# A change to a kernel

A Trainium2 kernel in raw Bass. Each change is traced through the code before it is run; then its result is given, and at the end why.

## The inputs

From the reference program:

~~~python
kernel_name = 'mk_conv_preact_d4_conv_nchw128_r4_27c86f'
~~~

The reference program's inputs, by name, type and shape:

~~~text
x: float32 [2, 32, 64, 64]
L0_conv_mean_table: float32 [16, 16, 32]
L0_conv_std_table: float32 [16, 16, 32]
L0_conv_weight: float32 [1, 32, 1, 1]
L0_conv_bias: float32 [1, 32, 1, 1]
L1_conv_gn_weight: float32 [32]
L1_conv_gn_bias: float32 [32]
L1_conv_w1: float32 [64, 32]
L1_conv_b1: float32 [64]
L1_conv_w2: float32 [32, 64]
L1_conv_b2: float32 [32]
L2_conv_ln_w: float32 [32]
L2_conv_ln_b: float32 [32]
L2_conv_W_in: float32 [128, 32]
L2_conv_conv_w: float32 [64, 4]
L2_conv_conv_b: float32 [64]
L2_conv_W_xproj: float32 [34, 64]
L2_conv_W_dt: float32 [64, 2]
L2_conv_b_dt: float32 [64]
L2_conv_A_log: float32 [64, 16]
L2_conv_D: float32 [64]
L2_conv_W_out: float32 [32, 64]
L3_conv_weight: float32 [32, 288]
L3_conv_offset_w: float32 [18, 32, 3, 3]
L3_conv_mask_w: float32 [9, 32, 3, 3]
~~~

## The kernel

This version passes the check below. Parts that the changes do not touch are left out, as marked.

~~~python
import concourse.bass as bass
import numpy as np
from concourse import mybir
from contextlib import ExitStack
F32 = mybir.dt.float32
BF16 = mybir.dt.bfloat16
U32 = mybir.dt.uint32
ALU = mybir.AluOpType
ACT = mybir.ActivationFunctionType
AX = mybir.AxisListType
P = 128
B, C, H, W = 2, 32, 64, 64
L = H * W
HALF = L // 2
BANK = 512
WP = W + 2
DI = 64
DS = 16
PAIRS = DS // 2
CHUNK = 1024
NCHUNK = L // CHUNK
TAPS = 9
SLOTS = 5
GROUPS = L // P
QUARTER = L // 4
GN_EPS = 1e-5
ROUND = 12582912.0
(M_IDENT, M_OWN, M_PRE, M_PAIR, M_CENTER, M_MEAN, M_LAP, M_DOWN, M_UPR, M_UP, M_UP0, M_PICKB) = range(12)
# ... lines 29 to 35 left out
W_ONE = 0
W_TWO = W_ONE + 2 * 128
# ... lines 38 to 40 left out
W_BC = W_INZ + 128
W_DTA = W_BC + 96
W_DTB = W_DTA + 64
W_OUT = W_DTB + 128
W_SUM = W_OUT + 32
W_OFF = W_SUM + 128
W_L3 = W_OFF + 3 * 32
NW = W_L3 + 4 * 32
class Chain:
    def __init__(self, sem):
        self.sem, self.n, self.loop = sem, 0, 0
    def __call__(self, engine, ins):
        ins.then_inc(self.sem, 1)
        self.n += 1
        engine.wait_ge(self.sem, self.loop + self.n)
# ... lines 56 to 60 left out
def build(nc, x, mats, vecs, wts, bic, anchors, base, sel, out):
    ctx = ExitStack()
    with ctx:
# ... lines 64 to 70 left out
        wt = sb("wt", [P, NW])
        PS = ctx.enter_context(nc.psum_tensor("PS", [P, 8, BANK], F32))
        def M(k, rows=slice(0, P), cols=slice(0, P)):
            return mat[rows, k, cols]
# ... lines 75 to 78 left out
        vchain = Chain(sem("dve_own"))
        def banks(first, n, rows=slice(0, P)):
            return PS[rows, first:first + n, :].rearrange("p b n -> p (b n)")
        def tell(engine, ins, signal, n=1):
            ins.then_inc(signal, 1)
            engine.wait_ge(signal, n)
# ... lines 85 to 93 left out
        def gn_bank_stats(v, q, rows=slice(0, P)):
            vchain(v, nc.vector.bn_stats(st6[rows, q, :], X[rows, q * BANK:(q + 1) * BANK]))
        def gn_partition_stats(v, rows=slice(0, P), banks_done=False):
# ... lines 97 to 103 left out
        def variance(v, n, eps, rows=slice(0, P)):
# ... lines 105 to 108 left out
        with ExitStack() as stage:
            bicubic = stage.enter_context(nc.sbuf_tensor("bicubic", [P, HALF], F32))
            patch = stage.enter_context(nc.sbuf_tensor("patch", [64, 2, 32], F32))
            LMS = stage.enter_context(nc.sbuf_tensor("LMS", [P, 2, P], F32))
            D = stage.enter_context(nc.sbuf_tensor("D", [P, 2, 3], F32))
# ... lines 114 to 121 left out
            with nc.Block() as block:
                @block.sync
                def _(sp):
                    for b in range(B):
                        for h in range(2):
                            q = 2 * b + h
                            sp.dma_start(X[32 * q:32 * q + 32, :], x_half[b, h]).then_inc(x_in, 16)
                    sp.dma_start(bicubic[0:64, :], bic).then_inc(bic_in, 16)
                    sp.dma_start(wt[:, :], wts).then_inc(rest_in, 16)
                    sp.wait_ge(rest_in, 16)
# ... lines 132 to 147 left out
                def _(pe):
# ... lines 149 to 151 left out
                    nc.tensor.matmul(PS[:, 0, 2:4], M(M_PRE), S2[:, :], start=True, stop=True).then_inc(totals0, 1)
                    pe.wait_ge(d_ready, 1)
                    for s in range(2):
                        last = nc.tensor.transpose(PS[0:3, 1, s * P:s * P + P], D[:, s, :], ident)
                    last.then_inc(dt_done, 1)
# ... lines 157 to 159 left out
                    for n in range(4):
                        for s in range(2):
                            last = nc.tensor.matmul(PS[:, 4 * s + n, :], LMS[:, s, :], bicubic[:, n * BANK:(n + 1) * BANK],
                                                    start=True, stop=True)
                        last.then_inc(maps_done, 1)
                @block.vector
                def _(v):
# ... lines 167 to 188 left out
                    nc.vector.tensor_tensor(D[:, 0, 2:3], D[:, 0, 2:3], mrs[:, 0:1], ALU.add).then_inc(d_ready, 1)
# ... lines 190 to 192 left out
                    for n in range(4):
                        cols = slice(n * BANK, (n + 1) * BANK)
# ... lines 195 to 199 left out
        with ExitStack() as stage:
# ... lines 201 to 218 left out
            VD = tile("VD", [P, 3, WP])
# ... lines 220 to 236 left out
            BELOW = ((1, WP, -1), (1, W + 1, 0), (0, W + 1, 1))
            def below_product(engine, j):
                lo, hi, dx = BELOW[j]
# ... lines 240 to 247 left out
            with nc.Block() as block:
# ... lines 249 to 273 left out
                def _(v):
# ... lines 275 to 285 left out
                    nc.vector.scalar_tensor_tensor(gn2[:, 1:2], gn2[:, 0:1], gn2[:, 0:1], gn2[:, 2:3],
                                                   ALU.mult, ALU.add).then_inc(S["gn_stats"], 1)
# ... lines 288 to 310 left out
                    for n, j in enumerate((1, 0, 2)):
                        lo, hi, dx = BELOW[j]
# ... lines 313 to 336 left out
                    for dx in (-1, 0, 1):
                        lo, hi = 1 + dx, W + 1 + dx
# ... lines 339 to 343 left out
                    for dx in (-1, 0, 1):
                        lo, hi = 1 + dx, W + 1 + dx
# ... lines 346 to 348 left out
                    for k in range(TAPS):
                        last = nc.vector.memset(rank[:, k, :], float(TAPS - 1 - k))
# ... lines 351 to 366 left out
                    for n, (neighbours, slots) in enumerate(SUMS):
                        if 0 in slots and n:
                            v.wait_ge(S["prod_free"], 1)
                        for k, slot in zip(neighbours, slots):
                            last = weighted(nc.vector, k, slot)
                        if len(slots) > 1:
                            vchain(v, last)
                            last = pair_sum(nc.vector, *slots)
                        last.then_inc(S["prod_ready"], 1)
# ... lines 376 to 379 left out
                    for n in range(4):
                        cols = slice(n * BANK, (n + 1) * BANK)
# ... lines 382 to 389 left out
                def _(act):
# ... lines 391 to 398 left out
                    for j, dst in enumerate((GD, GU)):
                        act.wait_ge(S["shift_done"], j + 1)
# ... lines 401 to 411 left out
                def _(pe):
                    pe.wait_ge(S["stats1"], 1)
                    nc.tensor.matmul(PS[:, 0, 0:2], M(M_OWN), S2[:, :], start=True, stop=True).then_inc(S["totals1"], 1)
                    pe.wait_ge(S["gn_stats"], 1)
                    nc.tensor.matmul(PS[:, 7, 0:2], M(M_PAIR), gn2[:, 0:2], start=True, stop=True).then_inc(S["gn_totals"], 1)
                    pe.wait_ge(S["gr_ready"], 1)
                    flat = GR[:, :, :].rearrange("p x c -> p (x c)")
                    def shift_rows(k):
                        for n in range(5):
                            hi = min((n + 1) * BANK, WP * C)
                            last = nc.tensor.matmul(PS[:, n, 0:hi - n * BANK], M(k), flat[:, n * BANK:hi], start=True, stop=True)
                        last.then_inc(S["shift_done"], 1)
                    shift_rows(M_DOWN)
                    pe.wait_ge(S["lap_in"], 1)
                    nc.tensor.matmul(PS[:, 6, 0:W], M(M_LAP), avg[:, 1:W + 1], start=True, stop=True).then_inc(S["lap_done"], 1)
# ... lines 427 to 429 left out
                    for dx in (-1, 0, 1):
                        o = PS[:, 5, (1 + dx) * W:(2 + dx) * W]
                        nc.tensor.matmul(o, M(M_UP), VD[:, 1 - dx, 1 + dx:1 + dx + W], start=True, stop=False)
                        last = nc.tensor.matmul(o, M(M_UP0), VD[:, 1 + dx, 1:W + 1], start=False, stop=True)
                    last.then_inc(S["dm_done"], 1)
# ... lines 435 to 438 left out
                    nc.tensor.matmul(PS[:, 6, WP:2 * WP], M(M_DOWN), rn[:, 1, :], start=True, stop=True).then_inc(S["rn_shift_done"], 1)
                    pe.wait_ge(S["mmT_ready"], 1)
                    nc.tensor.transpose(PS[0:2, 7, 0:2], mmT[:, :], M(M_IDENT, slice(0, 2), slice(0, 2))).then_inc(S["mmB_done"], 1)
                    pe.wait_ge(S["mmB_ready"], 1)
                    nc.tensor.matmul(PS[:, 7, 0:2], M(M_PICKB, slice(0, B)), mmB[:, :], start=True, stop=True).then_inc(S["rng_done"], 1)
# ... lines 444 to 446 left out
                    for t, slot in enumerate(order):
# ... lines 448 to 451 left out
                        for n in range(4):
                            last = nc.tensor.matmul(PS[:, n, :], ident,
                                                    prod[:, slot, 0:W, :].rearrange("p x c -> p (x c)")[:, n * BANK:(n + 1) * BANK],
                                                    start=(t == 0), stop=(t == len(order) - 1))
                        last.then_inc(S["prod_free"] if t < len(order) - 1 else S["agg_done"], 1)
                    def ffn_out(m):
                        n, r = m // 2, m % 2
                        pe.wait_ge(S["h_ready"], m + 1)
                        last = nc.tensor.matmul(PS[64 * r:64 * r + 64, n, :], wt[:, W_TWO:W_TWO + 64],
                                                hid[:, r, n * BANK:(n + 1) * BANK], start=True, stop=True)
                        if r == 1:
                            last.then_inc(S["f_psum"], 1)
# ... lines 464 to 475 left out
        UZ = sb("UZ", [P, 2 * L])
        u = UZ[:, 0:L]
        zy = UZ[:, L:2 * L]
# ... lines 479 to 486 left out
        def load_tokens(engine, b, h, shifts):
            q = 2 * b + h
            for j in shifts:
                first = h * HALF + 3 - j
                n = min(HALF, L - first)
                engine.dma_start(XN[32 * j:32 * j + 32, b, first:first + n], g[32 * q:32 * q + 32, 0:n]).then_inc(xn_in[b][h], 16)
        with ExitStack() as stage:
            sq = stage.enter_context(nc.sbuf_tensor("ln_sq", [P, HALF], F32))
# ... lines 495 to 498 left out
            with nc.Block() as block:
                @block.sync
                def _(sp):
                    sp.dma_start(selw[:, :], sel).then_inc(S["sel_in"], 16)
                    sp.wait_ge(S["zeroed"], 1)
                    sp.wait_ge(S["xn_ready"], 4)
                    load_tokens(sp, 0, 0, (0, 1))
                @block.tensor
                def _(pe):
                    nc.tensor.matmul(PS[0:DI, 4, 0:P], wt[0:2, W_DTA:W_DTA + DI], wt[0:2, W_DTB:W_DTB + P],
                                     start=True, stop=True).then_inc(S["dt_psum"], 1)
                    pe.wait_ge(S["stats"], 1)
                    nc.tensor.matmul(PS[:, 0, 0:2], M(M_OWN), S2[:, :], start=True, stop=True).then_inc(S["totals"], 1)
                    pe.wait_ge(S["g_ready"], 1)
# ... lines 513 to 521 left out
                def _(act):
                    nc.scalar.activation(negA[:, :], V(V_A, PAIRS), ACT.Exp).then_inc(S["expA_done"], 1)
                    act.wait_ge(S["sqrt_go"], 1)
                    nc.scalar.activation(std[:, 0:1], std[:, 0:1], ACT.Sqrt).then_inc(S["sqrt_done"], 1)
                    part = lambda n: sq[:, n * BANK:(n + 1) * BANK]
                    for n in range(4):
                        act.wait_ge(S["centered"], n + 1)
                        nc.scalar.activation(part(n), PS[:, n, :], ACT.Square).then_inc(S["squared"], 1)
                    for n in range(4):
                        act.wait_ge(S["var_done"], n + 1)
                        nc.scalar.activation(part(n), PS[:, 4 + n, :], ACT.Ln, bias=V(V_EPS)).then_inc(S["std_done"], 1)
                    for n in range(4):
                        act.wait_ge(S["std_done"], n + 1)
                        nc.scalar.activation(part(n), part(n), ACT.Exp, scale=-0.5).then_inc(S["rstd_done"], 1)
                    act.wait_ge(S["zeroed"], 1)
# ... lines 537 to 539 left out
                def _(v):
                    gn_partition_stats(v, banks_done=True).then_inc(S["stats"], 1)
                    v.wait_ge(S["totals"], 1)
                    vchain(v, nc.vector.tensor_copy(tot[:, 0:2], PS[:, 0, 0:2]))
                    variance(v, 1, GN_EPS).then_inc(S["sqrt_go"], 1)
                    v.wait_ge(S["sqrt_done"], 1)
                    vchain(v, nc.vector.reciprocal(rstd[:, 0:1], std[:, 0:1]))
                    vchain(v, nc.vector.scalar_tensor_tensor(nmrs[:, :], tot[:, 0:1], -1.0, rstd[:, 0:1], ALU.mult, ALU.mult))
                    tell(v, nc.vector.tensor_scalar(g[:, :], X[:, :], rstd[:, 0:1], nmrs[:, :], ALU.mult, ALU.add), S["g_ready"])
# ... lines 549 to 559 left out
                    for n in range(4):
                        cols = slice(n * BANK, (n + 1) * BANK)
                        v.wait_ge(S["rstd_done"], n + 1)
                        vchain(v, nc.vector.tensor_tensor(g[:, cols], PS[:, n, :], sq[:, cols], ALU.mult))
                        tell(v, nc.vector.tensor_scalar(g[:, cols], g[:, cols], V(V_LNW), V(V_LNB), ALU.mult, ALU.add), S["xn_ready"], n + 1)
# ... lines 565 to 574 left out
        parts = sb("parts", [96, L], BF16)
        prime = sb("prime", [P, 16])
        carry = sb("carry", [P, PAIRS])
        pr = {n: sem("proj_" + n) for n in ("xc_psum", "z_psum", "u_done", "z_done", "dt_psum", "v_ready", "bc_psum",
                                            "hi_done", "r_read", "clamp_done", "exp_done", "log_done", "mid_done", "parts_ready", "delta_ready")}
        sc = {n: sem("scan_" + n) for n in ("b_psum", "c_psum", "b_used", "exp_done", "h_done", "hc_done", "y_done", "y_used",
# ... lines 581 to 587 stand in the diff
        GLEN = (H + 2) * W
        G3s = [sb("G3", [96, GLEN])[:, :], UZ[0:96, 0:GLEN]]
        tabs = [t.rearrange("p (x k c) -> p x k c", k=4, c=C)
                for t in (chunk_buffer(0, 8), XN[:, :, :].rearrange("p b n -> p (b n)"))]
        temps = [XN[:, 0, :], scratch]
        tables = [nc.dram_tensor(f"corner_table_{b}", (L, 4 * C), F32, kind="Internal").ap() for b in range(B)]
        idx_all = sb("idx_all", [P, (B * GROUPS + SLOTS) * TAPS], U32)
        idx_slot = sb("idx_slot", [P, SLOTS, TAPS], U32)
        coef = sb("coef", [P, B * GROUPS, TAPS, 4])
        got = sb("got", [P, SLOTS, TAPS, 4, C])
# ... lines 598 to 602 left out
        prodg = sb("prodg", [P, TAPS, 4, C])
# ... lines 604 to 612 left out
        def group_weigh(v, G, slot, uses):
# ... lines 614 to 628 left out
            nc.vector.tensor_tensor(colg[:, 3 * P:3 * P + 3 * C].rearrange("p (t c) -> p t c", c=C),
                                    prodg[:, 6:9, 0, :], prodg[:, 6:9, 1, :], ALU.add).then_inc(l3["sum_done"], 1)
        def group_transpose(pe, G):
            pe.wait_ge(l3["sum_done"], G + 1)
            pe.wait_ge(l3["t_read"], G + 1)
            for r in range(4):
                last = nc.tensor.transpose(PS[:, 6, r * P:r * P + P], colg[:, r * P:r * P + P], ident)
            last.then_inc(l3["t_psum"], 1)
        def group_copy(act, G):
            act.wait_ge(l3["t_psum"], G + 2)
            act.wait_ge(l3["o_psum"], G + 1)
# ... lines 640 to 642 left out
        def group_multiply(pe, b, G, g):
# ... lines 644 to 648 left out
            nc.tensor.matmul(PS[0:C, 7, 0:P], M(M_IDENT, slice(0, 96), slice(0, C)), group_pixels(G3s[b], g),
                             start=False, stop=True).then_inc(l3["o_psum"], 1)
        def group_out(act, b, G, g):
            act.wait_ge(l3["o_psum"], G + 2)
# ... lines 653 to 666 left out
        def scalar_turn(act, G):
            if G >= 2:
                b = (G - 2) // GROUPS
                group_out(act, b, G - 2, G - 2 - b * GROUPS)
            if 1 <= G < B * GROUPS + 1:
# ... lines 672 to 675 left out
        def vector_turn(v, G):
            if G < B * GROUPS:
                group_weigh(v, G, G % SLOTS, G // SLOTS)
        def nothing(k):
            pass
        def project_delta(v, b, c):
            cols = bass.ds(c * CHUNK, CHUNK)
            v.wait_ge(pr["v_ready"], c + (4 * b + 1))
            v.wait_ge(pr["log_done"], c + (4 * b + 1))
# ... lines 685 to 691 stand in the diff
                if n % 4 == 0:
                    pe.wait_ge(xn_in[b][n // 4], 16 * 4)
                if n >= 2:
                    pe.wait_ge(pr["z_done"], 8 * b + n - 1)
                nc.tensor.matmul(PS[:, n % 2, :], wx[:, :], XN[:, b, cols], start=True, stop=True).then_inc(pr["xc_psum"], 1)
                nc.tensor.matmul(PS[:, 2 + n % 2, :], wt[:, W_INZ:W_INZ + P], XN[:, b, cols],
                                 start=True, stop=True).then_inc(pr["z_psum"], 1)
            def delta(c):
# ... lines 700 to 702 left out
                for n in range(2):
                    last = nc.tensor.matmul(PS[:, 4 + n, :], wdt[:, :], u[:, (2 * c + n) * BANK:(2 * c + n + 1) * BANK],
                                            start=True, stop=True)
                last.then_inc(pr["dt_psum"], 1)
            def b_and_c(c):
# ... lines 708 to 711 left out
                for n in range(2):
                    last = nc.tensor.matmul(PS[0:96, 2 * (c % 2) + n, :], wt[:, W_BC:W_BC + 96],
                                            u[:, (2 * c + n) * BANK:(2 * c + n + 1) * BANK], start=True, stop=True)
                last.then_inc(pr["bc_psum"], 1)
# ... lines 716 to 727 left out
        def project_scalar(act, b, between=nothing):
            def gated(n):
                k = 8 * b + n
                cols = slice(n * BANK, (n + 1) * BANK)
                act.wait_ge(pr["xc_psum"], k + 1)
                nc.scalar.activation(u[:, cols], PS[:, n % 2, :], ACT.Silu, bias=V(V_CB)).then_inc(pr["u_done"], 1)
                act.wait_ge(pr["z_psum"], k + 1)
                nc.scalar.activation(zy[:, cols], PS[:, 2 + n % 2, :], ACT.Silu).then_inc(pr["z_done"], 1)
# ... lines 736 to 742 left out
            def exp(c):
                act.wait_ge(pr["clamp_done"], 4 * b + c + 1)
                cols = slice(c * CHUNK, (c + 1) * CHUNK)
                nc.scalar.activation(log_tmps[b][:, cols], log_tmps[b][:, cols], ACT.Exp).then_inc(pr["exp_done"], 1)
            def log(c):
                act.wait_ge(pr["exp_done"], 4 * b + c + 1)
                cols = slice(c * CHUNK, (c + 1) * CHUNK)
                nc.scalar.activation(log_tmps[b][:, cols], log_tmps[b][:, cols], ACT.Ln, bias=1.0).then_inc(pr["log_done"], 1)
            for n in range(4):
                gated(n)
            between(0)
# ... lines 754 to 756 left out
            between(1)
            middle(0), high(2), exp(3), middle(1), log(0)
            between(2)
            high(3), middle(2), log(1), log(2), middle(3), log(3)
            between(3)
        def project_vector(v, b, between=nothing):
            def preactivation(c):
# ... lines 764 to 770 stand in the diff
                v.wait_ge(pr["hi_done"], 4 * b + c + 1)
                if c >= 2:
                    v.wait_ge(pr["mid_done"], 4 * b + c - 1)
                    v.wait_ge(pr["parts_ready"], 4 * b + c - 1)
                nc.vector.tensor_tensor(resid(c)[0:DI, :], banks(2 * (c % 2), 2, slice(0, DI)),
                                        parts[0:DI, c * CHUNK:(c + 1) * CHUNK], ALU.subtract).then_inc(pr["r_read"], 1)
            def low(c):
                rows = parts[0:32, c * CHUNK:(c + 1) * CHUNK]
                v.wait_ge(pr["mid_done"], 4 * b + c + 1)
                nc.vector.tensor_tensor(rows, resid(c)[0:32, :], rows, ALU.subtract).then_inc(pr["parts_ready"], 1)
            preactivation(0)
            between(0)
            preactivation(1), preactivation(2), left(0), preactivation(3), left(1)
            between(1)
            low(0), left(2), low(1)
            between(2)
# ... lines 787 to 796 left out
        def broadcast(pe, i, j, which, first, waited):
# ... lines 798 to 800 left out
            for n in range(2):
                last = nc.tensor.matmul(PS[:, first + n, :], selb[:, which, j, :],
                                        parts[:, bass.ds(i * CHUNK + n * BANK, BANK)], start=True, stop=True)
            last.then_inc(sc["c_psum" if which else "b_psum"], 1)
        def start_y(pe, i, c):
            pe.wait_ge(sc["y_used"], c + 1)
# ... lines 807 to 809 left out
        def add_states(pe, c, j):
            pe.wait_ge(sc["hc_done"], c * PAIRS + (j + 2))
            for n in range(2):
                last = nc.tensor.matmul(PS[:, 4 + n, :], wt[:, W_SUM:W_SUM + P], dBC[:, j % 2, n * BANK:(n + 1) * BANK],
                                        start=False, stop=(j == PAIRS - 1))
            last.then_inc(sc["y_done"], 1)
        def scan_tensor(pe, i, c, between=nothing, ends=False):
# ... lines 817 to 828 left out
        def scan_scalar(act, i, c, between=nothing):
# ... lines 830 to 837 left out
        def gate(v, tok, c):
            v.wait_ge(sc["y_done"], c * PAIRS + (PAIRS + 2))
            nc.vector.tensor_tensor(zy[:, tok], banks(4, 2), zy[:, tok], ALU.mult).then_inc(sc["y_used"], 1)
        def scan_vector(v, i, c, between=nothing):
            tok = bass.ds(i * CHUNK, CHUNK)
            vchain(v, nc.vector.tensor_tensor(du, dl[:, tok], u[:, tok], ALU.mult))
            for j in range(PAIRS):
                s = c * PAIRS + j
                v.wait_ge(sc["b_psum"], s + 1)
                tell(v, nc.vector.tensor_tensor(banks(0, 2), du, banks(0, 2), ALU.mult), sc["b_used"], s + 2)
                v.wait_ge(sc["exp_done"], s + 1)
                v.wait_ge(sc["hc_done"], s + 1)
                tell(v, nc.vector.tensor_tensor_scan(hs, dA[:, j % 2, :], banks(0, 2), carry[:, j:j + 1], ALU.mult, ALU.add),
# ... lines 851 to 854 left out
                nc.vector.tensor_tensor(dBC[:, j % 2, :], hs, banks(2, 2), ALU.mult).then_inc(sc["hc_done"], 1)
                if j in TURN_AFTER:
                    between(TURN_AFTER.index(j))
            gate(v, tok, c)
        LAST = NCHUNK * PAIRS
        def helped_tensor(pe, c):
            for j in range(PAIRS):
                s = c * PAIRS + j
                if s + 1 < LAST:
                    broadcast(pe, c, j + 1, 1, 2, (sc["hc_done"], s + 2))
                if j == 0:
                    start_y(pe, c, c)
# ... lines 867 to 872 stand in the diff
            nc.scalar.activation(Bs[s % 2], banks(0, 2), ACT.Copy).then_inc(sc["b_used"], 1)
        def helped_scalar(act, c):
            act.wait_ge(pr["delta_ready"], c + 1)
            for j in range(PAIRS):
                s = c * PAIRS + j
                act.wait_ge(sc["h_done"], s + 2)
                nc.scalar.activation(banks(6, 2), dl[:, c * CHUNK:(c + 1) * CHUNK], ACT.Exp,
                                     scale=negA[:, j:j + 1]).then_inc(sc["exp_done"], 1)
                if s + 2 < LAST:
                    copy_b(act, s + 2)
        def helped_gpsimd(pool, c):
            pool.wait_ge(sc["du_done"], c + 1)
            for j in range(PAIRS):
                s = c * PAIRS + j
                pool.wait_ge(sc["b_used"], s + 2)
                pool.wait_ge(sc["h_done"], s + 1)
                nc.gpsimd.tensor_tensor(dBu[j % 2], dus[c % 2], Bs[j % 2], ALU.mult).then_inc(sc["dbu_done"], 1)
        def helped_du(v, c):
            v.wait_ge(pr["delta_ready"], c + 1)
            if c >= 2:
                v.wait_ge(sc["dbu_done"], (c - 1) * PAIRS + 2)
            nc.vector.tensor_tensor(dus[c % 2], dl[:, c * CHUNK:(c + 1) * CHUNK], u[:, c * CHUNK:(c + 1) * CHUNK],
                                    ALU.mult).then_inc(sc["du_done"], 1)
        def helped_vector(v, c):
            for j in range(PAIRS):
                s = c * PAIRS + j
                v.wait_ge(sc["dbu_done"], s + 3)
                v.wait_ge(sc["exp_done"], s + 1)
                v.wait_ge(sc["hc_done"], s + 1)
                tell(v, nc.vector.tensor_tensor_scan(hs, banks(6, 2), dBu[j % 2], carry[:, j:j + 1], ALU.mult, ALU.add),
                     sc["h_done"], s + 3)
                nc.vector.tensor_copy(carry[:, j:j + 1], hs[:, CHUNK - 1:CHUNK])
                if j == 0 and c:
                    gate(v, slice((c - 1) * CHUNK, c * CHUNK), c - 1)
                v.wait_ge(sc["c_psum"], s + 1)
                v.wait_ge(sc["y_done"], s + 1)
                nc.vector.tensor_tensor(dBC[:, j % 2, :], hs, banks(2, 2), ALU.mult).then_inc(sc["hc_done"], 1)
                if j == 2 and c + 1 < NCHUNK:
                    project_delta(v, 0, c + 1)
# ... lines 912 to 939 stand in the diff
            g4 = temp(0, HALF)
            bases, yx, corner0 = (temp(HALF + 2 * n * k, 2 * n).rearrange("p (g k) -> p g k", k=2 * TAPS) for k in range(3))
            msk = temp(HALF + 6 * n, n).rearrange("p (g k) -> p g k", k=TAPS)
# ... lines 943 to 972 stand in the diff
                for n in range(2):
                    for q in range(4):
                        for dy in range(3):
# ... lines 976 to 987 stand in the diff
                                         ACT.Copy).then_inc(l3["below_in"], 1)
                between(0)
                between(1)
                act.wait_ge(l3["mask_in"], b + 1)
                nc.scalar.activation(msk, msk, ACT.Exp, scale=-1.0).then_inc(l3["mask_exp"], 1)
                between(2)
            def vector(v, between=nothing):
                vchain(v, nc.vector.memset(G3[:, 0:W], 0.0))
                tell(v, nc.vector.memset(G3[:, GLEN - W:GLEN], 0.0), l3["zeroed"], b + 1)
                gn_partition_stats(v, rows, banks_done=True).then_inc(l3["stats"], 1)
                v.wait_ge(l3["totals"], b + 1)
                vchain(v, nc.vector.tensor_copy(tot[rows, 0:2], PS[rows, 0, 0:2]))
                variance(v, 1, GN_EPS, rows).then_inc(l3["sqrt_go"], 1)
                v.wait_ge(l3["sqrt_done"], b + 1)
                vchain(v, nc.vector.reciprocal(rstd[rows, 0:1], std[rows, 0:1]))
# ... lines 1003 to 1033 stand in the diff
                vchain(v, nc.vector.scalar_tensor_tensor(flat, flat, -1.0, flat, ALU.mult, ALU.min))
                vchain(v, nc.vector.tensor_scalar(flat, flat, 1.0, 0.0, ALU.add, ALU.max))
                v.wait_ge(l3["mask_exp"], b + 1)
                vchain(v, nc.vector.tensor_scalar(msk, msk, 1.0, None, ALU.add))
                vchain(v, nc.vector.reciprocal(msk, msk))
                for r in range(2):
                    vchain(v, nc.vector.tensor_tensor(cm[:, r, :, :], hat[:, r, :, 0::2], msk, ALU.mult))
                    for s in range(2):
                        vchain(v, nc.vector.tensor_tensor(coef[:, gs, :, 2 * r + s], cm[:, r, :, :], hat[:, s, :, 1::2], ALU.mult))
                between(2)
# ... lines 1044 to 1048 left out
        IN_PREPARE = IN_SCAN + NCHUNK * TURNS
        REST = GROUPS + 2
        assert TURNS == SLOTS and (B * GROUPS - REST) % SLOTS == 0
        EARLY = 28
        with nc.Block() as block:
            @block.sync
            def _(sp):
                load_tokens(sp, 0, 1, range(4))
                for h in range(2):
                    load_tokens(sp, 1, h, range(4))
                for b in range(B):
                    prep[b][0](sp)
                for b in range(B):
                    for first, last in ((0, EARLY), (EARLY, GROUPS)):
                        sp.wait_ge(l3["o_read"], GROUPS * b + last + 1)
                        to, source = (t.rearrange("c (q n) -> c q n", q=4)[:, :, 32 * first:32 * last]
                                      for t in (out[b].rearrange("c y x -> c (y x)"), G3s[b][0:C, 0:L]))
                        sp.dma_start(to, source).then_inc(l3["out_dma"], 16)
                sp.wait_ge(l3["out_dma"], 16 * 2 * B)
            @block.gpsimd
            def _(pool):
                for c in range(NCHUNK):
# ... lines 1071 to 1078 stand in the diff
                    with nc.gpsimd.Fori(0, turns) as i:
                        for k in range(SLOTS):
                            slot = (first + k) % SLOTS
                            group_gather(pool, b, i * SLOTS + (first + SLOTS + k), slot, idx_slot[:, slot, :])
                    for G in range(first + SLOTS * (turns + 1), first + GROUPS):
                        group_gather(pool, b, G, G % SLOTS, idx_slot[:, G % SLOTS, :])
            @block.tensor
            def _(pe):
# ... lines 1087 to 1090 left out
                broadcast(pe, 0, 1, 0, 0, (sc["b_used"], 2))
                broadcast(pe, 0, 0, 1, 2, None)
                broadcast(pe, 0, 2, 0, 0, (sc["b_used"], 3))
                for c in range(NCHUNK):
# ... lines 1095 to 1115 left out
            def _(act):
# ... lines 1117 to 1130 left out
                with nc.scalar.Fori(0, (B * GROUPS - REST) // SLOTS) as i:
                    for k in range(SLOTS):
                        scalar_turn_in_loop(act, 1, i * SLOTS + (REST + k), i * SLOTS + (REST - GROUPS + k))
                scalar_turn(act, B * GROUPS)
                scalar_turn(act, B * GROUPS + 1)
            @block.vector
            def _(v):
                nc.vector.memset(idx_all[:, GROUPS * TAPS:], 0)
                nc.vector.memset(colg[:, :], 0.0)
                for k, (signal, n) in enumerate((
                        (sc["h_done"], 2), (sc["hc_done"], 1), (sc["y_done"], 2), (sc["y_used"], 1), (sc["b_used"], 1),
                        (sc["dbu_done"], 2),
                        (l3["prod_done"], SLOTS), (l3["t_psum"], 1), (l3["t_read"], 1), (l3["o_psum"], 1), (l3["o_read"], 1))):
                    nc.vector.memset(prime[:, k:k + 1], 0.0).then_inc(signal, n)
                vchain(v, nc.vector.memset(carry[:, :], 0.0))
                project_vector(v, 0)
# ... lines 1147 to 1153 stand in the diff
                v.wait_ge(pr["delta_ready"], 8)
                v.wait_ge(pr["parts_ready"], 8)
                with nc.vector.Fori(0, NCHUNK) as i:
                    vchain.enter(i, 1)
                    def turn(k):
                        G = i * TURNS + (IN_SCAN + k)
# ... lines 1160 to 1166 stand in the diff
                with nc.vector.Fori(0, (B * GROUPS - REST) // SLOTS) as i:
                    for k in range(SLOTS):
                        G = i * SLOTS + (REST + k)
                        group_weigh(v, G, (REST + k) % SLOTS, i + (REST + k) // SLOTS)
def _square_constants():
    m = np.zeros((NMAT, P, P), np.float32)
    i = np.arange(P)
    m[M_IDENT] = np.eye(P)
    same_channel = i[:, None] % C == i[None, :] % C
    m[M_OWN] = 0.5 * (same_channel & (i[:, None] // 64 == i[None, :] // 64))
    m[M_PRE] = 0.5 * (same_channel & (i[:, None] // 64 == 1))
    same_quadrant = i[:, None] // C == i[None, :] // C
    m[M_PAIR] = 0.5 * (same_quadrant & (i[:, None] // 2 == i[None, :] // 2))
    m[M_MEAN] = same_quadrant / C
    m[M_CENTER] = m[M_IDENT] - m[M_MEAN]
    for b in range(B):
        for y in range(H):
# ... lines 1184 to 1209 left out
def _bicubic_rows():
# ... lines 1211 to 1214 left out
    rows = np.zeros((64, HALF), np.float32)
    for h in range(2):
        part = k[:, h * HALF:(h + 1) * HALF]
        rows[h] = part[replaced]
        rows[32 + 16 * h:48 + 16 * h] = part
        rows[32 + 16 * h + replaced] = 0.0
    rows[2] = 1.0
# ... lines 1222 to 1232 left out
    for part in range(3):
# ... lines 1234 to 1238 left out
def kernel(**inputs):
# ... lines 1240 to 1256 left out
    for q in range(4):
        r = q % 2
        first = W_ONE + 128 * (q // 2) + 64 * r
# ... lines 1260 to 1268 left out
    for part in range(3):
# ... lines 1270 to 1279 left out
    l3 = a["L3_conv_weight"].reshape(C, C, TAPS).transpose(2, 1, 0)
# ... lines 1281 to 1295 left out
~~~

## The check

Each version is built for the chip and then run in the instruction-level simulator with its race detector on. The run must end, and the outputs must be finite and agree with the reference within bounds. A version can fail by a data race, a semaphore race, a deadlock, NaN or inf, wrong values, a read of memory that it has not written, or a refusal by the build. The simulator fills memory that was never written with NaN and refuses most reads of bytes that still belong to an earlier tile. The race detector takes semaphore waits and drains, with what follows from them, as order. Queue order serves between TensorE's matmuls and transposes, except in the row-tile case below; on another engine it does not order a compute instruction's write after an earlier compute instruction's read, whatever the distance. It also counts as data races, when nothing orders them, two engines on one PSUM bank and 32-partition quadrant, reads included; two matmuls from different row tiles of one tiling mode into one bank and quadrant; and two Pool instructions in which different Q7 cores both read or both write the same 16 partitions, the cores being counted from each operand's start partition. A wait on an engine's compute instruction covers its earlier compute instructions. Most reads of SBUF or PSUM bytes last written under another tensor's name are refused, padding included.

## Change 1, to the kernel above

~~~diff
--- before.py
+++ after.py
@@ -581,7 +581,7 @@
                                             "dbu_done", "du_done",
                                             "o_psum")}
         l3 = {n: sem("l3_" + n) for n in (
-            "stats", "totals", "sqrt_go", "sqrt_done", "g_ready", "corner_ready", "shift_done", "below_in", "below_ready", "table_in",
+            "stats", "totals", "sqrt_go", "sqrt_done", "g_ready", "corner_ready", "right_ready", "shift_done", "below_in", "below_ready", "table_in",
             "zeroed", "g3_in", "g3_ready", "off_psum", "mask_in", "mask_exp", "base_in", "resid_in",
             "idx_ready", "prod_done", "rows_done", "sum_done", "t_psum", "t_read", "o_psum", "o_read", "out_dma")}
         gathered = [sem(f"gathered{k}") for k in range(SLOTS)]
@@ -685,7 +685,8 @@
             nc.vector.tensor_tensor(dl[:, cols], dl[:, cols], log_tmps[b][:, cols], ALU.add).then_inc(pr["delta_ready"], 1)
         def project_tensor(pe, b, between=nothing):
             if b == 1:
-                pe.wait_ge(l3["below_ready"], 1)
+                pe.wait_ge(l3["below_in"], 4)
+                pe.wait_ge(l3["below_ready"], 4)
                 pe.wait_ge(l3["mask_in"], 1)
             def tokens(n):
                 cols = slice(n * BANK, (n + 1) * BANK)
@@ -764,7 +765,7 @@
                 cols = slice(c * CHUNK, (c + 1) * CHUNK)
                 v.wait_ge(pr["dt_psum"], 4 * b + c + 1)
                 if b == 1 and c == 0:
-                    v.wait_ge(l3["table_in"], 16)
+                    v.wait_ge(l3["table_in"], 32)
                 nc.vector.tensor_scalar(log_tmps[b][:, cols], banks(4, 2), V(V_BDT), 20.0, ALU.add, ALU.min).then_inc(pr["clamp_done"], 1)
                 nc.vector.tensor_scalar(dl[:, cols], banks(4, 2), bdt20[:, :], 0.0, ALU.add, ALU.max).then_inc(pr["v_ready"], 1)
             def left(c):
@@ -867,6 +868,8 @@
                 add_states(pe, c, j)
                 if s + 3 < LAST:
                     broadcast(pe, c, j + 3, 0, 0, (sc["b_used"], s + 4))
+                if c == NCHUNK - 1 and j in (5, 6):
+                    output_first(pe, j - 5)
         def copy_b(act, s):
             act.wait_ge(sc["dbu_done"], s + 1)
             act.wait_ge(sc["b_psum"], s + 1)
@@ -912,28 +915,37 @@
                 if j == 4 and c + 1 < NCHUNK:
                     helped_du(v, c + 1)
             if c == NCHUNK - 1:
+                output_vector(v, 0, (0, 1))
                 gate(v, slice(c * CHUNK, (c + 1) * CHUNK), c)
+        def output_half(pe, b, h, n):
+            q = 2 * b + h
+            last = nc.tensor.matmul(PS[32 * q:32 * q + 32, n, :], wt[:, W_OUT:W_OUT + C],
+                                    zy[:, h * HALF + n * BANK:h * HALF + (n + 1) * BANK], start=True, stop=True)
+            if h == 1:
+                last.then_inc(sc["o_psum"], 1)
+        def output_first(pe, n):
+            pe.wait_ge(sc["b_used"], LAST + 1)
+            pe.wait_ge(sc["y_used"], NCHUNK)
+            for h in range(2):
+                output_half(pe, 0, h, n)
         def output_tensor(pe, b):
-            for h, n in ((0, 0), (0, 1), (0, 2), (0, 3), (1, 0), (1, 1), (1, 2), (1, 3)):
-                if (h, n) == (0, 0):
-                    pe.wait_ge(sc["hc_done"], NCHUNK * PAIRS * (b + 1) + 1)
-                if (h, n) == (1, 2):
+            pe.wait_ge(sc["hc_done"], LAST * (b + 1) + 1)
+            for n in range(2 - 2 * b, 4):
+                output_half(pe, b, 0, n)
+            for n in range(2 - 2 * b, 4):
+                if n == 2:
                     pe.wait_ge(sc["y_used"], NCHUNK * (b + 1) + 1)
-                q = 2 * b + h
-                last = nc.tensor.matmul(PS[32 * q:32 * q + 32, n, :], wt[:, W_OUT:W_OUT + C],
-                                        zy[:, h * HALF + n * BANK:h * HALF + (n + 1) * BANK], start=True, stop=True)
-                if h == 1:
-                    last.then_inc(sc["o_psum"], 1)
-        def output_vector(v, b):
+                output_half(pe, b, 1, n)
+        def output_vector(v, b, banks_of):
             rows = slice(64 * b, 64 * b + 64)
-            for n in range(4):
+            for n in banks_of:
                 cols = slice(n * BANK, (n + 1) * BANK)
                 v.wait_ge(sc["o_psum"], 4 * b + n + 1)
                 vchain(v, nc.vector.tensor_tensor(X[rows, cols], X[rows, cols], PS[rows, n, :], ALU.add))
                 gn_bank_stats(v, n, rows)
         def prepare(b):
             rows = slice(64 * b, 64 * b + 64)
-            n = GROUPS * TAPS
+            n = n_idx = GROUPS * TAPS
             G3, tab = G3s[b], tabs[b]
             def temp(first, count):
                 return temps[b][:, first:first + count]
@@ -943,30 +955,33 @@
             om = scratch[:, 8 * CHUNK:9 * CHUNK].rearrange("p (g k) -> p g k", k=32)
             hat = temp(0, 4 * n).rearrange("p (r g k) -> p r g k", r=2, k=2 * TAPS)
             cm = temp(4 * n, 2 * n).rearrange("p (r g k) -> p r g k", r=2, k=TAPS)
+            def load_image(engine, h):
+                for j in range(3):
+                    first = W + h * HALF - (j - 1)
+                    engine.dma_start(G3[32 * j:32 * j + 32, first:first + HALF],
+                                     g4[64 * b + 32 * h:64 * b + 32 * h + 32, :]).then_inc(l3["g3_in"], 16)
             def sync(sp):
                 sp.wait_ge(l3["zeroed"], b + 1)
                 sp.dma_start(bases.rearrange("p g k -> p (g k)"), base).then_inc(l3["base_in"], 16)
                 sp.wait_ge(l3["g_ready"], b + 1)
-                for h in range(2):
-                    for j in range(3):
-                        first = W + h * HALF - (j - 1)
-                        sp.dma_start(G3[32 * j:32 * j + 32, first:first + HALF],
-                                     g4[64 * b + 32 * h:64 * b + 32 * h + 32, :]).then_inc(l3["g3_in"], 16)
-                sp.wait_ge(l3["corner_ready"], b + 1)
-                sp.wait_ge(l3["below_ready"], b + 1)
-                sp.dma_start(tables[b].rearrange("(y x) n -> y (x n)", y=H),
-                             tab[rows, :, :, :].rearrange("p x k c -> p (x k c)")).then_inc(l3["table_in"], 16)
-                sp.wait_ge(l3["off_psum"], b + 1)
+                load_image(sp, 0)
+                for k, (first, last) in enumerate(((0, W // 2 - 1), (W // 2 - 1, W))):
+                    sp.wait_ge(l3["right_ready"], 2 * b + k + 1)
+                    sp.wait_ge(l3["below_in"], 4 * b + 2 * k + 2)
+                    sp.wait_ge(l3["below_ready"], 4 * b + 2 * k + 2)
+                    sp.dma_start(tables[b].rearrange("(y x) n -> y x n", y=H)[:, first:last, :].rearrange("y x n -> y (x n)"),
+                                 tab[rows, first:last, :, :].rearrange("p x k c -> p (x k c)")).then_inc(l3["table_in"], 16)
+                sp.wait_ge(l3["off_psum"], 2 * b + 2)
                 for h in range(2):
                     q = 2 * b + h
                     sp.dma_start(G3[0:C, h * HALF:(h + 1) * HALF], X[32 * q:32 * q + 32, :]).then_inc(l3["resid_in"], 16)
-                sp.wait_ge(l3["table_in"], 16 * (b + 1))
+                sp.wait_ge(l3["table_in"], 32 * (b + 1))
             def tensor(pe, between=nothing):
                 pe.wait_ge(l3["stats"], b + 1)
                 nc.tensor.matmul(PS[rows, 0, 0:2], M(M_OWN, rows, rows), S2[rows, :], start=True, stop=True).then_inc(l3["totals"], 1)
-                pe.wait_ge(l3["corner_ready"], b + 1)
                 for n in range(4):
-                    nc.tensor.matmul(PS[rows, n, :], M(M_DOWN, cols=rows), tab[:, 16 * n:16 * n + 16, 0, :],
+                    pe.wait_ge(l3["corner_ready"], 4 * b + n + 1)
+                    nc.tensor.matmul(PS[rows, n, :], M(M_DOWN, rows, rows), tab[rows, 16 * n:16 * n + 16, 0, :],
                                      start=True, stop=True).then_inc(l3["shift_done"], 1)
                 between(0)
                 pe.wait_ge(l3["g3_ready"], b + 1)
@@ -976,12 +991,15 @@
                             first = q * QUARTER + n * BANK + dy * W
                             last = nc.tensor.matmul(PS[32 * q:32 * q + 32, 4 + n, :], wt[0:96, W_OFF + 32 * dy:W_OFF + 32 * dy + 32],
                                                     G3[:, first:first + BANK], start=(dy == 0), stop=(dy == 2))
-                last.then_inc(l3["off_psum"], 1)
+                    last.then_inc(l3["off_psum"], 1)
                 between(1)
                 between(2)
             def scalar(act, between=nothing):
                 act.wait_ge(l3["sqrt_go"], b + 1)
                 nc.scalar.activation(std[rows, 0:1], std[rows, 0:1], ACT.Sqrt).then_inc(l3["sqrt_done"], 1)
+                act.wait_ge(l3["zeroed"], b + 1)
+                act.wait_ge(l3["g_ready"], b + 1)
+                load_image(act, 1)
                 for n in range(4):
                     act.wait_ge(l3["shift_done"], 4 * b + n + 1)
                     nc.scalar.activation(tab[rows, 16 * n:16 * n + 16, 2, :], PS[rows, n, :].rearrange("p (x c) -> p x c", c=C),
@@ -1003,31 +1021,48 @@
                 vchain(v, nc.vector.scalar_tensor_tensor(nmrs[rows, :], tot[rows, 0:1], -1.0, rstd[rows, 0:1], ALU.mult, ALU.mult))
                 tell(v, nc.vector.tensor_scalar(g4[rows, :], X[rows, :], rstd[rows, 0:1], nmrs[rows, :], ALU.mult, ALU.add),
                      l3["g_ready"], b + 1)
-                vchain(v, nc.vector.memset(tab[rows, W - 1, 1::2, :], 0.0))
-                vchain(v, nc.vector.memset(tab[64 - 64 * b:P - 64 * b, :, 0, :], 0.0))
-                vchain(v, nc.vector.transpose(tab[rows, :, 0, :], g4[rows, :].rearrange("p (y x) -> p x y", x=W)))
-                tell(v, nc.vector.tensor_copy(tab[rows, 0:W - 1, 1, :], tab[rows, 1:W, 0, :]), l3["corner_ready"], b + 1)
-                between(0)
+                for n in range(4):
+                    xs = slice(16 * n, 16 * n + 16)
+                    nc.vector.transpose(tab[rows, xs, 0, :], g4[rows, :].rearrange("p (y x) -> p x y", x=W)[:, xs, :]
+                                        ).then_inc(l3["corner_ready"], 1)
+                nc.vector.memset(tab[rows, W - 1, 1::2, :], 0.0)
+                v.wait_ge(l3["corner_ready"], 4 * b + 2)
+                nc.vector.tensor_copy(tab[rows, 0:W // 2 - 1, 1, :], tab[rows, 1:W // 2, 0, :]).then_inc(l3["right_ready"], 1)
+                v.wait_ge(l3["corner_ready"], 4 * b + 4)
+                nc.vector.tensor_copy(tab[rows, W // 2 - 1:W - 1, 1, :], tab[rows, W // 2:W, 0, :]).then_inc(l3["right_ready"], 1)
+                for n in range(4):
+                    lo, hi = max(16 * n, 1), 16 * n + 16
+                    v.wait_ge(l3["below_in"], 4 * b + n + 1)
+                    nc.vector.tensor_copy(tab[rows, lo - 1:hi - 1, 3, :],
+                                          PS[rows, n, (lo - 16 * n) * C:].rearrange("p (x c) -> p x c", c=C)
+                                          ).then_inc(l3["below_ready"], 1)
                 cols = G3.rearrange("p (y x) -> p y x", x=W)
                 v.wait_ge(l3["g3_in"], 96 * (b + 1))
                 vchain(v, nc.vector.memset(cols[0:32, :, 0], 0.0))
                 tell(v, nc.vector.memset(cols[64:96, :, W - 1], 0.0), l3["g3_ready"], b + 1)
-                v.wait_ge(l3["below_in"], 4 * b + 4)
-                nc.vector.tensor_copy(tab[rows, 0:W - 1, 3, :], tab[rows, 1:W, 2, :]).then_inc(l3["below_ready"], 1)
+                between(0)
                 v.wait_ge(l3["base_in"], 16 * (b + 1))
-                v.wait_ge(l3["off_psum"], b + 1)
-                vchain(v, nc.vector.transpose(om.rearrange("p g k -> p (g k)"), banks(4, 2)))
-                vchain(v, nc.vector.tensor_tensor(yx, om[:, :, 0:18], bases, ALU.add))
+                gs = slice(b * GROUPS, (b + 1) * GROUPS)
+                def positions(half):
+                    part = slice(16 * half, 16 * half + 16)
+                    v.wait_ge(l3["off_psum"], 2 * b + half + 1)
+                    vchain(v, nc.vector.transpose(om[:, part, :].rearrange("p g k -> p (g k)"), PS[:, 4 + half, :]))
+                    vchain(v, nc.vector.tensor_tensor(yx[:, part, :], om[:, part, 0:18], bases[:, part, :], ALU.add))
+                def corners(half):
+                    part = slice(16 * half, 16 * half + 16)
+                    vchain(v, nc.vector.tensor_scalar(corner0[:, part, :], yx[:, part, :], 0.5, 0.0, ALU.subtract, ALU.max))
+                    vchain(v, nc.vector.tensor_scalar(corner0[:, part, :], corner0[:, part, :], float(H - 2), ROUND, ALU.min, ALU.add))
+                    vchain(v, nc.vector.tensor_scalar(corner0[:, part, :], corner0[:, part, :], ROUND, None, ALU.subtract))
+                    vchain(v, nc.vector.scalar_tensor_tensor(
+                        idx_all[:, b * n_idx:(b + 1) * n_idx].rearrange("p (g k) -> p g k", k=TAPS)[:, part, :],
+                        corner0[:, part, 0::2], float(W), corner0[:, part, 1::2], ALU.mult, ALU.add))
+                    nc.vector.memset(prime[:, 12 + 2 * b + half:13 + 2 * b + half], 0.0).then_inc(l3["idx_ready"], 1)
+                positions(0)
+                corners(0)
+                positions(1)
                 tell(v, nc.vector.tensor_copy(msk, om[:, :, 18:27]), l3["mask_in"], b + 1)
                 between(1)
-                vchain(v, nc.vector.tensor_scalar(corner0, yx, 0.5, 0.0, ALU.subtract, ALU.max))
-                vchain(v, nc.vector.tensor_scalar(corner0, corner0, float(H - 2), ROUND, ALU.min, ALU.add))
-                vchain(v, nc.vector.tensor_scalar(corner0, corner0, ROUND, None, ALU.subtract))
-                gs = slice(b * GROUPS, (b + 1) * GROUPS)
-                vchain(v, nc.vector.scalar_tensor_tensor(
-                    idx_all[:, b * n:(b + 1) * n].rearrange("p (g k) -> p g k", k=TAPS),
-                    corner0[:, :, 0::2], float(W), corner0[:, :, 1::2], ALU.mult, ALU.add))
-                nc.vector.memset(prime[:, 12 + b:13 + b], 0.0).then_inc(l3["idx_ready"], 1)
+                corners(1)
                 vchain(v, nc.vector.tensor_tensor(hat[:, 0, :, :], yx, corner0, ALU.subtract))
                 vchain(v, nc.vector.tensor_scalar(hat[:, 1, :, :], hat[:, 0, :, :], 1.0, None, ALU.subtract))
                 flat = hat.rearrange("p r g k -> p (r g k)")
@@ -1071,8 +1106,8 @@
                     helped_gpsimd(pool, c)
                 for b in range(B):
                     first = b * GROUPS
-                    pool.wait_ge(l3["table_in"], 16 * (b + 1))
-                    pool.wait_ge(l3["idx_ready"], b + 1)
+                    pool.wait_ge(l3["table_in"], 32 * (b + 1))
+                    pool.wait_ge(l3["idx_ready"], 2 * b + 1)
                     for G in range(first, first + SLOTS):
                         group_gather(pool, b, G, G % SLOTS, idx_all[:, G * TAPS:(G + 1) * TAPS])
                     turns = GROUPS // SLOTS - 1
@@ -1147,7 +1182,7 @@
                 v.wait_ge(pr["parts_ready"], 4)
                 for c in range(NCHUNK):
                     helped_vector(v, c)
-                output_vector(v, 0)
+                output_vector(v, 0, (2, 3))
                 prep[0][3](v)
                 project_vector(v, 1, lambda k: vector_turn(v, k))
                 vchain(v, nc.vector.memset(carry[:, :], 0.0))
@@ -1160,7 +1195,7 @@
                         group_weigh(v, G, (IN_SCAN + k) % SLOTS, i + (IN_SCAN + k) // SLOTS)
                     scan_vector(v, i, i + NCHUNK, turn)
                 vchain.leave(NCHUNK)
-                output_vector(v, 1)
+                output_vector(v, 1, range(4))
                 prep[1][3](v, lambda k: vector_turn(v, IN_PREPARE + k))
                 for G in range(IN_PREPARE + 3, REST):
                     vector_turn(v, G)
~~~

### Trace

1. The hunks, in order.
- `l3` gains `right_ready`.
- `project_tensor`, b == 1: waits `below_in` 4 and `below_ready` 4.
- `preactivation`: `table_in` 32.
- `helped_tensor`: `output_first` at c = 3, j = 5, 6 (PSUM banks 0, 1).
- `helped_vector` calls `output_vector(v, 0, (0, 1))`; `output_tensor` is split into halves; `n_idx` is added.
- `sync`: `load_image` for h = 0 only, two table DMAs on `table_in`, `off_psum` 2b+2; `tensor`: a wait per quarter, `M(M_DOWN, rows, rows)`.
- `off_psum` increments once per n; ScalarE issues `load_image(act, 1)`.
- `vector`: four transposes, two slot-1 copies, four slot-3 copies from PSUM banks 0 to 3; `positions` and `corners` per half; `prime` columns 12 to 15.
- Pool: `table_in` 32(b+1), `idx_ready` 2b+1.
- The `output_vector` calls take bank lists.

2. Can `output_first` overwrite banks 0, 1 too early? LAST = 32. `b_used` is primed to 1 and `copy_b(act, s)` adds one, so 33 means the copy for s = 31 has read banks 0, 1. That copy is issued in step s = 29 and needs `h_done` 31, `dbu_done` 32 and `b_psum` 32. Broadcast 31 is issued at s = 28, before j = 5. `h_done` 31 is scan 28; `dbu_done` 32 is product 29, which needs `b_used` 31 and `h_done` 30. None needs TensorE work after j = 5, so there is no cycle.

3. Is `zy` gated? `y_used` is primed to 1, so 4 means gates 0, 1, 2 are done. For n = 0, 1 the columns are 0..1024 (chunk 0) and 2048..3072 (chunk 2). Both are covered. In `output_tensor(pe, 0)`, n runs over 2, 3: h = 0 reads chunk 1 into banks 2, 3 after `hc_done` 33, the last read of `banks(2, 2)`; h = 1 reads chunk 3 after `y_used` 5. `o_psum` counts 1, 2 from `output_first` and 3, 4 afterwards, matching `4 * b + n + 1`. For b = 1, `range(0, 4)` reproduces the old order, with counts 5 to 8.

4. `output_vector(v, 0, (0, 1))` reads banks 0, 1 while TensorE writes 2 to 5. It precedes `gate` for chunk 3, and `o_psum` 2 does not depend on that gate. The banks are disjoint.

5. Corner table on VectorE, b = 0. Transposes raise `corner_ready` to 1..4. The first copy reads x = 1..31 of slot 0 after count 2; the second reads 32..63 after count 4. `memset(tab[rows, W - 1, 1::2, :])` carries no increment, but x = 63 belongs to the second table DMA, which waits `right_ready` 2, a later VectorE instruction. The matmul now reads only `rows`, so the removed memset of the other half has no reader left.

6. Slot-3 copies. n = 0: lo = 1, hi = 16, x = 0..14 from columns 32..512, 15 × 32 on both sides. n = 1: x = 15..30; n = 3: x = 47..62. Each waits `below_in` n+1, so ScalarE has left bank n, and no two engines share it. The first table DMA covers x = 0..30: slot 1 from `right_ready` 1, slot 2 from `below_in` 2, slot 3 from `below_ready` 2. The second waits 2, 4, 4. Coverage is complete.

7. `table_in` and `g3_in`. Two DMAs share `table_in`, but every wait is at the full 32 or 64. Batch 1's first table DMA is issued after `sp.wait_ge(l3["table_in"], 32)`. `g3_in` receives 3 × 16 from SP and 3 × 16 from ScalarE, waited at 96 and 192. ScalarE waits `zeroed` and `g_ready` first, as SP does. The h = 0 and h = 1 ranges in one row block meet at W + 2048 − (j − 1) without overlap. `hat` overwrites `g4` after `g3_in` 96 and after the `corner_ready` waits on VectorE.

8. Offsets. `off_psum` reaches 1 after bank 4 and 2 after bank 5. `positions(0)` reads bank 4 while TensorE writes bank 5. `om[:, part, :]` is 16 × 32 = 512 columns, one bank. `mask_in` follows both transposes, so `project_tensor` for b = 1 still finds banks 4, 5 free. The loop `for n in range(4)` rebinds `n` inside `vector`, and the index slice uses `n_idx` = 288 instead; `hat`, `cm` and `temp` slices were formed earlier. `prime` columns are 12, 13, 14, 15 of 16, clear of the primed columns 0 to 10.

9. Indices against the gathers. `idx_ready` counts 1, 2 for b = 0 and 3, 4 for b = 1. Pool waits 2b+1, which covers groups 0..15 only. The first five gathers read groups 0..4 directly. Is a later group's index read before `corners(1)` writes it? Each later gather reuses a slot, and `prod_done` is primed to SLOTS, which points to a wait on `group_weigh` of the group five earlier. For b = 0, `prep[0][3](v)` has no turns, and the first `group_weigh` comes in `project_vector(v, 1, ...)`, after `corners(1)` and many `vchain` waits. The body of `group_gather` and the writer of `idx_slot` are left out.

10. For b = 1, first = 32, and group 48 is the first of the second half. Its gather would follow the weighing of group 43. REST = 34 and `for G in range(IN_PREPARE + 3, REST)` show that the turns inside `prep[1][3]` lie below group 34. Group 43 is weighed in the final loop, after `corners(1)`. A fill of `idx_slot` five groups ahead reaches at most group 38 during those turns, inside the first half, written before `between(1)`. The turn `between(0)` precedes `positions(0)`, as it did before the change.

11. Does moving `between(0)` later on VectorE block TensorE? TensorE runs `between(0)` after the shift matmuls and before waiting `g3_ready`. VectorE now signals `g3_ready` before its turn G = IN_PREPARE, whose `sum_done` is needed by `group_transpose(pe, G)`. VectorE reaches that turn after `below_in` 8 and `g3_in` 192, both issued by ScalarE before its own `between(0)` and dependent only on the shift matmuls. So the turn is reached whichever group TensorE waits for, and no cycle forms.

12. Banks 0 to 3 after the slot-3 copies. For b = 0 the next writer is `project_tensor` for b = 1, which waits `below_ready` 4. For b = 1 the printed later TensorE writes go to banks 4 to 7. The matmul with `rows` 64..127 matches `M(M_OWN, rows, rows)` in position; in bank 0 it follows `corner_ready`, which follows `totals`, and earlier output matmuls are ordered through `o_psum` and `stats`.

13. Weighing. No printed line yields a certain fault. The riskiest new access is Pool's read of second-half indices under `idx_ready` 2b+1, expected to be closed by slot reuse behind `prod_done`, whose increments come after `corners(1)`. Next is `output_first` in banks 0, 1, closed by `pe.wait_ge(sc["b_used"], LAST + 1)`. The forecast is a pass, with a data race the likeliest alternative.

Verdict before the run: it passes the check (chance of passing: 72 in 100).

### Result

The version passed the check. It also gave the right result on a Trainium2 chip.

## Why change 1 passed

A near version failed with a data race:

~~~text
PsumBankConflict: PSUM bank conflict (core 0): Activation READ(PS) and the earlier DVE READ(PS) both use PSUM bank 0, partitions 0-31, and nothing orders them: the earlier instruction is DVE instruction #351 and engine Activation is only synchronized with DVE instructions through #344.
Prior Instruction I-3928 : DVE TensorCopy wait:S[l3_shift_done]>=1 out=[dt.float32@scratch_set+96:[[9216, 64], [128, 15], [1, 32]]] in=[dt.float32@PS_set+32:[[4096, 64], [1, 480]]]  update:S[l3_below_ready]++1
[cut]
~~~

From that version to this one:

~~~diff
--- before.py
+++ after.py
@@ -1033,5 +1033,5 @@
                 for n in range(4):
                     lo, hi = max(16 * n, 1), 16 * n + 16
-                    v.wait_ge(l3["shift_done"], 4 * b + n + 1)
+                    v.wait_ge(l3["below_in"], 4 * b + n + 1)
                     nc.vector.tensor_copy(tab[rows, lo - 1:hi - 1, 3, :],
                                           PS[rows, n, (lo - 16 * n) * C:].rearrange("p (x c) -> p x c", c=C)
~~~

Change 1 gives PSUM banks 0 to 3 a second reader. ScalarE copies `PS[rows, n, :]` into slot 2 of `tab`, and the new VectorE `tensor_copy` reads `PS[rows, n, (lo - 16 * n) * C:]` into slot 3. The rule comes from the check and from the Trainium skill, "PSUM — Partial Sum Buffer": two engines on one bank and quadrant collide, reads against reads included, and colliding readers mostly get wrong data.

The line that holds it is `v.wait_ge(l3["below_in"], 4 * b + n + 1)`. ScalarE's copy raises `below_in` on completion, so VectorE enters bank n only after ScalarE has left it.

The near version waited on `shift_done`, which orders each reader after the matmul but not against the other. Its message shows this: I-3928 waits `l3_shift_done` >= 1, reads 480 elements from offset 32 (15 × 32, so n = 0, lo = 1) and updates `l3_below_ready`. The message cuts off the ScalarE instruction; it is likely the slot-2 copy for n = 0, which waits on the same count. Before the change, slot 3 was copied from SBUF slot 2, so VectorE made no such PSUM read. The near version on a chip: not run.

The trace in hindsight. Step 6 decided it: "Each waits `below_in` n+1, so ScalarE has left bank n". Step 13 ranked Pool's index reads and `output_first` as riskiest and omitted this access, where the near version broke.

Step 11 is false in one detail. It says `g3_in` 192 is issued by ScalarE and depends only on the shift matmuls, but SP issues three of each batch's six image DMAs with `load_image(sp, 0)`, as step 7 counts, and both engines wait on `zeroed` and `g_ready` for them. Its conclusion stands, since VectorE raises both of those before that turn.

Steps 9 and 10 rested on the left-out `group_gather`, `group_weigh` waits and `idx_slot` writer; step 11 on left-out turn bodies; step 12 on printed TensorE writes alone. The pass settles these doubts for the checked run: no race on second-half indices under `idx_ready` 2b+1, and no cycle from the moved `between(0)`. The correct chip result agrees, without showing every schedule.

To carry over. When a copy's source moves from SBUF to a PSUM bank that another engine also reads, check that one reader waits on the other reader's completion semaphore; a shared wait on the producing matmul leaves the two unordered in that bank and quadrant.
